# A change to a kernel

A Trainium2 kernel in raw Bass. Each change is traced through the code before it is run; then its result is given, and at the end why.

## The inputs

From the reference program:

~~~python
kernel_name = 'mk_flamingo_gated_d2_seqx_r8_8bfa4c'
~~~

The reference program's inputs, by name, type and shape:

~~~text
x: float32 [4, 256, 256]
ctx_512: float32 [4, 256, 64]
g_xattn: float32 [2]
g_ffn: float32 [2]
L0_xattn_W_k: float32 [64, 64]
L0_xattn_b_k: float32 [64]
L0_xattn_ln_gamma: float32 [256]
L0_xattn_ln_beta: float32 [256]
L0_ffn_gate_w: float32 [1024, 256]
L0_ffn_gate_b: float32 [1024]
L0_ffn_val_w: float32 [1024, 256]
L0_ffn_val_b: float32 [1024]
L0_ffn_out_w: float32 [256, 1024]
L0_ffn_out_b: float32 [256]
L1_xattn_Wq: float32 [2048, 256]
L1_xattn_w_kc_q: float32 [16, 128, 192]
L1_xattn_w_kc_kv: float32 [16, 128, 64]
L1_xattn_W_qr: float32 [16, 192, 64]
L1_xattn_W_kr: float32 [16, 64, 64]
L1_xattn_Wo: float32 [256, 2048]
L1_ffn_gating_w: float32 [256, 8]
L1_ffn_w1: float32 [8, 256, 1024]
L1_ffn_b1: float32 [8, 1024]
L1_ffn_w2: float32 [8, 1024, 256]
L1_ffn_b2: float32 [8, 256]
~~~

## The kernel

This version passes the check below. Parts that the changes do not touch are left out, as marked.

~~~python
from contextlib import ExitStack
import numpy as np
import concourse.bass as bass
from concourse import mybir
ALU = mybir.AluOpType
ACT = mybir.ActivationFunctionType
AX = mybir.AxisListType
F32 = mybir.dt.float32
F16 = mybir.dt.float16
BF16 = mybir.dt.bfloat16
U32 = mybir.dt.uint32
P = 128
B, S, D = 4, 256, 256
T = B * S
NT = T // P
TPB = S // P
KC = D // P
DC = 64
FH = 4 * D
NH, HK, DCQ = 16, 128, 192
HALF = DCQ // 2
G = 4
NG = NH // G
QT = G * HALF // P
NGB = B * NG
NHB = B * NH
NE, TOPK, EH = 8, 2, 1024
MH = EH // P
CAP = -(-T * TOPK * 5 // (NE * 4))
SLOTS = NE * CAP
RW = 2 * D + 2 * (1 + NE)
WS = 64.0
MAGIC = 12582912.0
PASSES = ((0, 0), (0, 1), (1, 0))
TURN = (0, 2, 1, 3)
def program(nc, A, out):
    ctx = ExitStack()
    with ctx:
        def sb(name, shape, dt=F32):
            return ctx.enter_context(nc.sbuf_tensor(name, shape, dt))
        def sem(name):
            return ctx.enter_context(nc.semaphore(name))
        def carve(arena, kb):
            at = [0]
            def take(shape, dt=F32):
                n = int(np.prod(shape)) * (4 if dt in (F32, U32) else 2) // 4
                a = arena[:, at[0]:at[0] + n]
                at[0] += n
                assert at[0] <= kb * 256, (at[0], kb)
                if dt != F32:
                    a = a.bitcast(dt)
                if len(shape) == 2:
                    a = a.rearrange("p (a b) -> p a b", a=shape[0])
                if len(shape) == 3:
                    a = a.rearrange("p (a b c) -> p a b c", a=shape[0], b=shape[1])
                return a
            return take
        psum = ctx.enter_context(nc.psum_tensor("psum", [P, 8 * 512], F32))
        bank = [psum[:, 512 * i:512 * i + 512] for i in range(8)]
# ... lines 60 to 62 left out
        identf = sb("identf", [P, P])
        ident16 = sb("ident16", [P, P], F16)
# ... lines 65 to 75 left out
        mhalf = sb("mhalf", [P, NT])
        magic = sb("magic", [P, 1])
        rstd = sb("rstd", [P, NT])
        lp = carve(sb("lp", [P, 74 * 256]), 74)
        yt_f = lp([KC, T])
        yth = yt_f[:, 0, :].bitcast(F16).rearrange("p (a b) -> p a b", a=KC)
        ytl = yt_f[:, 1, :].bitcast(F16).rearrange("p (a b) -> p a b", a=KC)
# ... lines 83 to 86 left out
        tabs = lp([2 * QT * 2 * S])
        cosq, sinq = [tabs[:, i * 2 * QT * S:(i + 1) * 2 * QT * S].rearrange("p (a b) -> p a b", a=QT) for i in range(2)]
        kvt = [lp([T], F16) for _ in range(2)]
        kvr = [lp([NT, DC], F16) for _ in range(2)]
        lw = sb("lw", [P, 34 * 256])
        se = sb("se", [P, 69 * 256])
        w0 = carve(lw, 34)
# ... lines 94 to 118 left out
        qT = w1([2, D], BF16)
        fo = w1([D])
        w2 = carve(lw, 34)
        raw = w2([2, 512])
        t1 = w2([2, 512])
        t2 = w2([2, 512])
        rope = w2([QT, 512])
        qz = [w2([2, 512], F16) for _ in range(2)]
        e_sb = w2([2, 512])
        at = [w2([2, 512], F16) for _ in range(2)]
        cxn = w2([512])
        ct = [w2([512], F16) for _ in range(2)]
        kvdup = raw.rearrange("p a b -> p (a b)").rearrange("p (t j d) -> p t j d", t=NT, j=2)
        nmax = sb("nmax", [P, 2, TPB])
        esum = sb("esum", [P, 2, TPB, G])
        rsum = sb("rsum", [P, 2, TPB, G])
        kcos = sb("kcos", [P, TPB, DC])
        ksin = sb("ksin", [P, TPB, DC])
        s1 = carve(se, 69)
# ... lines 138 to 168 left out
        rows = rows_w.bitcast(F16).rearrange("p (t c) -> p t c", t=NT)
# ... lines 170 to 172 left out
        yt4 = s3([KC, S])
# ... lines 174 to 185 left out
        gwt = sb("gwt", [P, KC, NE])
        trib = sb("trib", [P, P], BF16)
        onesb = sb("onesb", [P, P], BF16)
# ... lines 189 to 212 left out
        buf_d = nc.dram_tensor("dispatch", (SLOTS + P, RW // 2), U32).ap()
# ... lines 214 to 233 left out
        v_kr, p_kr, a_kr, v_krl = sem("v_kr"), sem("p_kr"), sem("a_kr"), sem("v_krl")
        p_qb, v_t1, v_t2, g_rope = sem("p_qb"), sem("v_t1"), sem("v_t2"), sem("g_rope")
        p_qz, a_qz, v_qz = sem("p_qz"), sem("a_qz"), sem("v_qz")
        p_sc, v_max, a_exp, p_at, a_at, v_at, p_cx = (sem("p_sc"), sem("v_max"), sem("a_exp"), sem("p_at"),
                                                     sem("a_at"), sem("v_at"), sem("p_cx"))
        v_norm, p_ct, a_ct, v_ct, p_out = sem("v_norm"), sem("p_ct"), sem("a_ct"), sem("v_ct"), sem("p_out")
        v_y3, g_row, p_yT3, a_yT3, p_lg = sem("v_y3"), sem("g_row"), sem("p_yT3"), sem("a_yT3"), sem("p_lg")
        v_el, a_el, v_oh, p_pos, v_idx, v_meta = sem("v_el"), sem("a_el"), sem("v_oh"), sem("p_pos"), sem("v_idx"), sem("v_meta")
# ... lines 242 to 244 left out
        UD = 5 * FH // 8
        NCONST = 16 * 14
        KB = 3 * NG + NH // 2
        NSET = KB + 8
# ... lines 249 to 257 left out
            return bk, st, [m[:, :, :, g * G * HALF + 2 * P:(g + 1) * G * HALF] for m in m1]
        def tiles_at(n):
            g, h = n // G, n % G
            return [c for c in {2: [QT * (g + 2)], 3: [QT * (g + 2) + 1, QT * (g + 2) + 2]}.get(h, []) if c < QT * NGB]
        def routed(n, at):
            return [n // NH - 1] if n >= NH and n % NH == at else []
        def tile_bank(c):
            return bank[(0, 1, 0)[c % QT]]
        def pair_of(b):
            return slice(TPB * b, TPB * b + TPB)
        block = ctx.enter_context(nc.Block())
# ... lines 269 to 330 left out
        def _(pool):
            chain = [0]
            def link(ins):
                chain[0] += 1
                ins.then_inc(c_pool, 1)
                pool.wait_ge(c_pool, chain[0])
# ... lines 337 to 341 left out
            def inv_std(a, b, stat, src, ve, dst, eps):
                link(nc.gpsimd.tensor_scalar(ve[:, a:b], src[:, a:b, 1], eps, None, ALU.add))
                nc.gpsimd.tensor_tensor(dst[:, a:b], ve[:, a:b], mhalf[:, a:b], ALU.pow).then_inc(stat, 1)
# ... lines 345 to 359 left out
            def set_low(u):
                pool.wait_ge(a_set, u + 1)
                _, src, dst = unit(u)
                nc.gpsimd.tensor_tensor(dst[1], src, dst[0], ALU.subtract).then_inc(g_set, 1)
# ... lines 364 to 369 left out
            def rows_std(b):
                pool.wait_ge(s_stat, 3 + b)
                inv_std(TPB * b, TPB * b + TPB, s_rstd, mv, vareps, rstd, 1e-5)
# ... lines 373 to 381 left out
            def rotate(c):
                pool.wait_ge(v_t2, 2 * c + 2)
                pool.wait_ge(v_t1, c + 1)
                if c >= QT:
                    pool.wait_ge(p_qz, c // QT)
                nc.gpsimd.tensor_tensor(rope[:, c % QT, :], t1[:, c % 2, :], t2[:, c % 2, :], ALU.add)\
                    .then_inc(g_rope, 1)
            def route_std(b):
                pool.wait_ge(s_stat, 3 + B + b)
                inv_std(TPB * b, TPB * b + TPB, s_rstd, mv, vareps, rstd, 1e-5)
            def route_rows(b):
                for t in (TPB * b, TPB * b + 1):
                    pool.wait_ge(v_y3, t + 1)
                    link(nc.gpsimd.tensor_copy(rows[:, t, 0:D], y_sb[:, t, :]))
                    nc.gpsimd.tensor_tensor(rows[:, t, D:2 * D], y_sb[:, t, :], rows[:, t, 0:D], ALU.subtract)\
                        .then_inc(g_row, 1)
            def route_out(b):
                pool.wait_ge(v_idx, b + 1)
                pool.wait_ge(g_row, TPB * (b + 1))
                if b == 0:
                    pool.wait_ge(d_zero, 16 * (SLOTS // (2 * CAP)))
                for i in range(TPB * TOPK * b, TPB * TOPK * (b + 1)):
                    nc.gpsimd.indirect_dma_start(
                        out=buf_d[:, :], out_offset=bass.IndirectOffsetOnAxis(ap=scat[:, i:i + 1], axis=0),
                        in_=rows_u[:, i // TOPK, :], in_offset=None).then_inc(d_scat, 16)
            for c in range(2 * QT):
                rotate(c)
            for n in range(NHB):
                for c in tiles_at(n):
                    rotate(c)
                for b in routed(n, 3):
                    route_std(b)
                for b in routed(n, 4):
                    route_rows(b)
                for b in routed(n, 13):
                    route_out(b)
            route_std(B - 1)
            route_rows(B - 1)
            route_out(B - 1)
            def add_rows(e, i):
                k = 3 * e + i
                w = min(P, CAP - P * i)
                pool.wait_ge(v_oe, k + 1)
                if k == 0:
                    pool.wait_ge(d_out, 16 * B)
# ... lines 427 to 444 left out
        def _(act):
            A_ = nc.scalar.activation
# ... lines 447 to 527 left out
                A_(yth[:, :, b * S:(b + 1) * S], bank[b % 2][:, :].rearrange("p (a b) -> p a b", a=KC), ACT.Copy)\
                    .then_inc(a_yT2, 1)
            act.wait_ge(v_kr, 2)
            A_(kvr[0], kvdup[:, :, 0, :], ACT.Copy).then_inc(a_kr, 1)
            for i in range(2):
                act.wait_ge(p_kr, i + 1)
                A_(kvt[0][:, 512 * i:512 * i + 512], bank[2 + i][:, :], ACT.Copy).then_inc(a_kr, 1)
            def qz_high(g):
                act.wait_ge(p_qz, g + 1)
                if g >= 2:
                    act.wait_ge(p_sc, G * (g - 1))
                A_(qz[0][:, g % 2, :].rearrange("p (a b) -> p a b", a=2), qz_ps, ACT.Copy).then_inc(a_qz, 1)
            def exps(n):
                g, h = n // G, n % G
                act.wait_ge(v_max, n + 1)
                if n >= 2:
                    act.wait_ge(p_at, n - 1)
                if h == 0 and g >= 2:
                    act.wait_ge(v_norm, g - 1)
                for st in range(TPB):
                    A_(e_sb[:, n % 2, st * S:(st + 1) * S], bank[3 + n % 2][:, st * S:(st + 1) * S], ACT.Exp,
                       bias=nmax[:, n % 2, st:st + 1], accum_out=esum[:, g % 2, st, TURN[h]:TURN[h] + 1]).then_inc(a_exp, 1)
            def at_high(n):
                act.wait_ge(p_at, n + 1)
                if n >= 2:
                    act.wait_ge(p_cx, n - 1)
                A_(at[0][:, n % 2, :], bank[5][:, :], ACT.Copy).then_inc(a_at, 1)
            def ct_high(g):
                act.wait_ge(p_ct, g + 1)
                if g >= 1:
                    act.wait_ge(p_out, g)
                A_(ct[0], bank[2][:, :], ACT.Copy).then_inc(a_ct, 1)
            def split_high(k):
                e, q = k // 4, k % 4
                act.wait_ge(d_e, 32 * (e + 1))
                if e >= 2:
                    act.wait_ge(p_oe, 3 * (e - 1))
                A_(we[q // 2][0][:, e % 2, (q % 2) * EH:(q % 2 + 1) * EH],
                   eraw[:, q // 2, (q % 2) * EH:(q % 2 + 1) * EH], ACT.Copy, scale=WS).then_inc(a_we, 1)
            def route_turned(b):
                act.wait_ge(p_yT3, b + 1)
                if b >= 1:
                    act.wait_ge(p_lg, b)
                A_(yt4, bank[0][:, :].rearrange("p (a b) -> p a b", a=KC), ACT.Copy).then_inc(a_yT3, 1)
            def route_exp(b):
                act.wait_ge(v_el, b + 1)
                A_(el[:, pair_of(b), :], el[:, pair_of(b), :], ACT.Exp).then_inc(a_el, 1)
            qz_high(0)
            exps(0)
            for n in range(NHB):
                g, h = n // G, n % G
                at_high(n)
                if n + 1 < NHB:
                    exps(n + 1)
                if h == 1 and g + 1 < NGB:
                    qz_high(g + 1)
                if h == 2 and g >= 1:
                    ct_high(g - 1)
                if n in (24, 28, 32, 36):
                    split_high((n - 24) // 4)
                for b in routed(n, 5):
                    route_turned(b)
                for b in routed(n, 10):
                    route_exp(b)
# ... lines 592 to 612 left out
        def _(dve):
            V = nc.vector
            chain = [0]
            def link(ins):
                chain[0] += 1
                ins.then_inc(c_dve, 1)
                dve.wait_ge(c_dve, chain[0])
            def normed(t, sig):
                V.tensor_scalar(y_sb[:, t, :], x_sb[:, t, :], mv[:, t, 0:1], rstd[:, t:t + 1],
                                ALU.subtract, ALU.mult).then_inc(sig, 1)
# ... lines 623 to 772 left out
            for j in range(2):
                V.tensor_copy(kt[:, :, j, :], ctx_n[:, :, :]).then_inc(v_kr, 1)
            norm_rows(B - 1)
            for b in range(B):
                dve.wait_ge(a_yT2, b + 1)
                V.tensor_tensor(ytl[:, :, b * S:(b + 1) * S], bank[b % 2][:, :].rearrange("p (a b) -> p a b", a=KC),
                                yth[:, :, b * S:(b + 1) * S], ALU.subtract).then_inc(v_yT2, 1)
            dve.wait_ge(a_kr, 1)
            V.tensor_tensor(kvr[1], kt[:, :, 0, :], kvr[0], ALU.subtract).then_inc(v_krl, 1)
            for i in range(2):
                dve.wait_ge(a_kr, i + 2)
                V.tensor_tensor(kvt[1][:, 512 * i:512 * i + 512], bank[2 + i][:, :],
                                kvt[0][:, 512 * i:512 * i + 512], ALU.subtract).then_inc(v_krl, 1)
            V.tensor_scalar(tgx1[:, :], tgx[:, 1:2], 1.0 / WS, None, ALU.mult)
            dve.wait_ge(d_t, 32)
            dve.wait_ge(v_krl, 3)
            def turn(c):
                dve.wait_ge(p_qb, c + 1)
                if c >= 2:
                    dve.wait_ge(g_rope, c - 1)
                r = tile_bank(c).rearrange("p (h s) -> p h s", h=2)
                sn = sinq[:, c % QT, :].rearrange("p (h s) -> p h s", h=2)
                o = t2[:, c % 2, :].rearrange("p (h s) -> p h s", h=2)
                V.tensor_tensor(o[:, 0, :], r[:, 1, :], sn[:, 0, :], ALU.mult).then_inc(v_t2, 1)
                V.tensor_tensor(o[:, 1, :], r[:, 0, :], sn[:, 1, :], ALU.mult).then_inc(v_t2, 1)
                V.tensor_tensor(t1[:, c % 2, :], tile_bank(c)[:, :], cosq[:, c % QT, :], ALU.mult).then_inc(v_t1, 1)
            def qz_low(g):
                dve.wait_ge(a_qz, g + 1)
                hi, lo = [q[:, g % 2, :].rearrange("p (a b) -> p a b", a=2) for q in qz]
                V.tensor_tensor(lo, qz_ps, hi, ALU.subtract).then_inc(v_qz, 1)
            def maxima(n):
                dve.wait_ge(p_sc, n + 1)
                if n >= 2:
                    dve.wait_ge(a_exp, TPB * (n - 1))
                V.tensor_reduce(nmax[:, n % 2, :], bank[3 + n % 2][:, :].rearrange("p (a b) -> p a b", a=TPB),
                                AX.X, ALU.max, negate=True).then_inc(v_max, 1)
            def at_low(n):
                dve.wait_ge(a_at, n + 1)
                V.tensor_tensor(at[1][:, n % 2, :], bank[5][:, :], at[0][:, n % 2, :], ALU.subtract).then_inc(v_at, 1)
            def norm(g):
                dve.wait_ge(a_exp, TPB * G * (g + 1))
                rs = rsum[:, g % 2].rearrange("p a b -> p (a b)")
                link(V.reciprocal(rs, esum[:, g % 2].rearrange("p a b -> p (a b)")))
                dve.wait_ge(p_cx, G * (g + 1))
                if g >= 1:
                    dve.wait_ge(p_ct, g)
                V.tensor_tensor(cxn.rearrange("p (a b) -> p a b", b=DC),
                                bank[6][:, :].rearrange("p (a b) -> p a b", b=DC),
                                rs.unsqueeze(2).broadcast_to([P, TPB * G, DC]), ALU.mult).then_inc(v_norm, 1)
            def ct_low(g):
                dve.wait_ge(a_ct, g + 1)
                V.tensor_tensor(ct[1], bank[2][:, :], ct[0], ALU.subtract).then_inc(v_ct, 1)
            def update(b):
                dve.wait_ge(p_out, NG * (b + 1))
                ts = slice(TPB * b, TPB * b + TPB)
                V.scalar_tensor_tensor(x_sb[:, ts, :], bank[7][:, :].rearrange("p (a b) -> p a b", a=TPB), tgx1[:, 0:1],
# ... lines 829 to 835 left out
            def route_stats(b):
                dve.wait_ge(s_upd, 2 * NT + b + 1)
                stats_of(b)
# ... lines 839 to 842 left out
            def route_logits(b):
                ts = pair_of(b)
                dve.wait_ge(p_lg, b + 1)
                lg = bank[0][:, 0:TPB * NE].rearrange("p (a b) -> p a b", a=TPB)
                link(V.tensor_reduce(mx[:, ts], lg, AX.X, ALU.max))
                V.tensor_tensor(el[:, ts, :], lg, mx[:, ts].unsqueeze(2).broadcast_to([P, TPB, NE]), ALU.subtract)\
                    .then_inc(v_el, 1)
# ... lines 850 to 880 left out
            def route_place(b):
                ts = pair_of(b)
                js = slice(TPB * TOPK * b, TPB * TOPK * (b + 1))
                dve.wait_ge(p_pos, b + 1)
                cnt = bank[0][:, 0:TPB * NE].rearrange("p (a b) -> p a b", a=TPB)
                for k in range(TOPK):
                    ins = V.tensor_tensor(pr[:, ts, k, :], cnt, oh[:, ts, k, :], ALU.mult)
                link(ins)
# ... lines 889 to 893 left out
                                            ALU.subtract, ALU.mult))
                V.tensor_scalar(scat[:, js], sl2[:, ts, :].rearrange("p a b -> p (a b)"), spare[:, 0:1], None, ALU.add)\
                    .then_inc(v_idx, 1)
            for g in range(2):
                for c in range(QT * g, QT * g + QT):
                    turn(c)
                if g == 0:
                    qz_low(0)
            maxima(0)
            maxima(1)
            for n in range(NHB):
                g, h = n // G, n % G
                if n % 2 == 1 and n + 1 < NHB:
                    maxima(n + 1)
                at_low(n)
                if h == 0 and g >= 1:
                    norm(g - 1)
                if n % 2 == 1 and n + 2 < NHB:
                    maxima(n + 2)
                for c in tiles_at(n):
                    turn(c)
                if h == 1 and g + 1 < NGB:
                    qz_low(g + 1)
                if h == 2 and g >= 1:
                    ct_low(g - 1)
                if h == 3 and g >= 1 and g % NG == 0:
# ... lines 920 to 980 left out
        def _(pe):
            M = nc.tensor.matmul
            TR = nc.tensor.transpose
# ... lines 984 to 1129 left out
            def queries(c):
                g, t = c // QT, c % QT
                b, col = g // NG, (g % NG) * G * HALF + t * P
                if c == 0:
                    pe.wait_ge(v_yT2, B)
                    pe.wait_ge(g_set, KB)
                if t == 1 and g >= 1:
                    pe.wait_ge(v_qz, g)
                if t == 0 and c >= 1:
                    pe.wait_ge(v_t1, c)
                if t == 2:
                    pe.wait_ge(v_t1, c - 1)
                for half in range(2):
                    n = 0
                    for a, w in PASSES:
                        for kc in range(KC):
                            ins = M(tile_bank(c)[:, half * S:(half + 1) * S], m1[w][:, kc, half, col:col + P],
                                    (yth, ytl)[a][:, kc, b * S:(b + 1) * S], start=(n == 0), stop=(n == 5))
                            n += 1
                ins.then_inc(p_qb, 1)
            def latent(g):
                pe.wait_ge(g_rope, QT * (g + 1))
                if g == 0:
                    pe.wait_ge(a_set, NSET)
                    pe.wait_ge(v_krl, 3)
                if g >= 1:
                    pe.wait_ge(v_qz, g)
                if g >= 3:
                    pe.wait_ge(v_ct, g - 2)
                x, y = bank[1], bank[2]
                for half in range(2):
                    z = zp[:, (g % NG) * 2 + half, :]
                    cols = slice(half * S, (half + 1) * S)
                    for t, po in ((0, 0), (1, DC)):
                        M(x[po:po + DC, 0:S], z[0:DC, t * DC:(t + 1) * DC], rope[0:DC, t, cols],
                          start=(half == 0), stop=False, skip_group_check=True)
                        M(y[po:po + DC, 0:S], z[DC:P, t * DC:(t + 1) * DC], rope[DC:P, t, cols],
                          start=(half == 0), stop=False, skip_group_check=True)
                for half in range(2):
                    z = zp[:, (g % NG) * 2 + half, :]
                    cols = slice(half * S, (half + 1) * S)
                    M(x[:, 0:S], z[0:DC, P:2 * P], rope[0:DC, 2, cols], start=False, stop=(half == 1),
                      skip_group_check=True)
                    ins = M(y[:, 0:S], z[DC:P, P:2 * P], rope[DC:P, 2, cols], start=False, stop=(half == 1),
                            skip_group_check=True)
                ins.then_inc(p_qz, 1)
            def scores(p):
                g, pair = p // 2, p % 2
                b = g // NG
                if pair == 0:
                    pe.wait_ge(v_qz, g + 1)
                if p >= 1:
                    pe.wait_ge(a_exp, TPB * 2 * p)
                for st in range(TPB):
                    col = pair * S + st * P
                    for i, (a, w) in enumerate(PASSES):
                        done = st == TPB - 1 and i == 2
                        top = M(bank[3][:, st * S:(st + 1) * S], qz[a][0:DC, g % 2, col:col + P],
                                kvt[w][0:DC, b * S:(b + 1) * S], start=(i == 0), stop=(i == 2))
                        if done:
                            top.then_inc(p_sc, 1)
                        low = M(bank[4][:, st * S:(st + 1) * S], qz[a][DC:P, g % 2, col:col + P],
                                kvt[w][DC:P, b * S:(b + 1) * S], start=(i == 0), stop=(i == 2))
                        if done:
                            low.then_inc(p_sc, 1)
            def turn_scores(n):
                pe.wait_ge(a_exp, TPB * (n + 1))
                if n >= 1:
                    pe.wait_ge(v_at, n)
                for st in range(TPB):
                    for lt in range(TPB):
                        ins = TR(bank[5][:, lt * S + st * P:lt * S + (st + 1) * P],
                                 e_sb[:, n % 2, st * S + lt * P:st * S + (lt + 1) * P], identf[:, :])
                ins.then_inc(p_at, 1)
            def context(n):
                g, h, b = n // G, n % G, n // NH
                at64 = TURN[h] * DC
                pe.wait_ge(v_at, n + 1)
                if h == 0 and g >= 1:
                    pe.wait_ge(v_norm, g)
                for st in range(TPB):
                    k = 0
                    for lt in range(TPB):
                        for a, w in PASSES:
                            ins = M(bank[6][:, st * S + at64:st * S + at64 + DC],
                                    at[a][:, n % 2, lt * S + st * P:lt * S + (st + 1) * P],
                                    kvr[w][:, TPB * b + lt, :], start=(k == 0), stop=(k == 5))
                            k += 1
                ins.then_inc(p_cx, 1)
            def turn_context(g):
                pe.wait_ge(v_norm, g + 1)
                pe.wait_ge(v_qz, min(g + 3, NGB))
                for st in range(TPB):
                    for pair in range(2):
                        ins = TR(bank[2][:, pair * S + st * P:pair * S + (st + 1) * P],
                                 cxn[:, st * S + pair * P:st * S + (pair + 1) * P], identf[:, :])
                ins.then_inc(p_ct, 1)
            def project(g):
                b = g // NG
                pe.wait_ge(v_ct, g + 1)
                if g % NG == 0 and b >= 1:
                    pe.wait_ge(s_upd, 2 * NT + b)
                for pair in range(2):
                    for a, w in PASSES:
                        for st in range(TPB):
                            first = g % NG == 0 and pair == 0 and (a, w) == (0, 0)
                            last = g % NG == NG - 1 and pair == 1 and (a, w) == PASSES[-1]
                            ins = M(bank[7][:, st * S:(st + 1) * S], ct[a][:, pair * S + st * P:pair * S + (st + 1) * P],
                                    nn[w][:, 2 * (g % NG) + pair, :], start=(first and st == 0), stop=last,
                                    skip_group_check=True)
                ins.then_inc(p_out, 1)
            def route_turn(b):
                pe.wait_ge(v_y3, TPB * (b + 1))
                pe.wait_ge(v_t1, min(QT * (NG * (b + 1) + 3), QT * NGB))
                for it in range(TPB):
                    for kc in range(KC):
                        ins = TR(bank[0][:, kc * S + it * P:kc * S + (it + 1) * P],
                                 y_sb[:, TPB * b + it, kc * P:(kc + 1) * P], identf[:, :])
                ins.then_inc(p_yT3, 1)
            def route_logits(b):
                pe.wait_ge(a_yT3, b + 1)
                pe.wait_ge(v_t1, min(QT * (NG * (b + 1) + 4), QT * NGB))
                for t in range(TPB):
                    for kc in range(KC):
                        ins = M(bank[0][:, t * NE:(t + 1) * NE], yt4[:, kc, t * P:(t + 1) * P], gwt[:, kc, :],
                                start=(kc == 0), stop=(kc == KC - 1))
                ins.then_inc(p_lg, 1)
            def route_count(b):
                pe.wait_ge(v_oh, b + 1)
                pe.wait_ge(v_t1, min(QT * (NG * (b + 1) + 5), QT * NGB))
                oh2 = ohs[:, :, :].rearrange("p a b -> p (a b)")
                t0 = TPB * b
                M(bank[0][:, 0:TPB * NE], trib[:, :], oh2[:, t0 * NE:(t0 + TPB) * NE], start=True, stop=False,
                  skip_group_check=True)
                for j in range(t0):
                    M(bank[0][:, 0:TPB * NE], onesb[:, :], oh2[:, j * NE:(j + TPB) * NE], start=False, stop=False,
                      skip_group_check=True)
                M(bank[0][:, NE:2 * NE], onesb[:, :], oh2[:, 0:NE], start=False, stop=True,
                  skip_group_check=True).then_inc(p_pos, 1)
            for g in range(2):
                for c in range(QT * g, QT * g + QT):
                    queries(c)
                if g == 0:
                    latent(0)
            scores(0)
            for n in range(NHB):
                g, h = n // G, n % G
                if n % 2 == 1 and n + 1 < NHB:
                    scores((n + 1) // 2)
                turn_scores(n)
                if n >= 1:
                    context(n - 1)
                for b in routed(n, 6):
                    pe.wait_ge(a_yT3, b + 1)
                for b in routed(n, 10):
                    pe.wait_ge(v_el, b + 1)
                for b in routed(n, 14):
                    pe.wait_ge(v_idx, b + 1)
                for c in tiles_at(n):
                    queries(c)
                if h == 1 and g + 1 < NGB:
                    latent(g + 1)
                if h == 2 and g >= 1:
                    turn_context(g - 1)
                if h == 3 and g >= 1:
                    project(g - 1)
                for b in routed(n, 5):
                    route_turn(b)
                for b in routed(n, 8):
                    route_logits(b)
                for b in routed(n, 12):
                    route_count(b)
            context(NHB - 1)
            turn_context(NGB - 1)
# ... lines 1304 to 1353 left out
def tables():
# ... lines 1355 to 1361 left out
    at = np.concatenate([np.arange(2 * P) % DC, DC + np.arange(P) % (HALF - DC)])
    both = [np.stack([t[:, at].T, t[:, at + HALF].T], axis=1) for t in (cos, sin)]
    cosq, sinq = [(b.reshape(QT, P, 2 * S).transpose(1, 0, 2) / np.float32(WS)).astype(np.float32) for b in both]
    ks, kc = rot(S, DC)
# ... lines 1366 to 1370 left out
    return {
# ... lines 1372 to 1374 left out
        "iota8": np.tile(np.arange(NE, dtype=np.float32), (P, 1)),
    }
def kernel(**inputs):
# ... lines 1378 to 1383 left out
        for hh in range(G):
# ... lines 1385 to 1407 left out
    for name, v in arrays.items():
        v = np.ascontiguousarray(v)
        feeds[f"in_{name}"] = v
        aps[name] = nc.dram_tensor(f"in_{name}", v.shape, mybir.dt.from_np(v.dtype), kind="ExternalInput").ap()
    out = nc.dram_tensor("out_x", (T + CAP, D), F32, kind="ExternalOutput").ap()
# ... lines 1413 to 1416 left out
~~~

## The check

Each version is built for the chip and then run in the instruction-level simulator with its race detector on. The run must end, and the outputs must be finite and agree with the reference within bounds. A version can fail by a data race, a semaphore race, a deadlock, NaN or inf, wrong values, a read of memory that it has not written, or a refusal by the build. The simulator fills memory that was never written with NaN and refuses most reads of bytes that still belong to an earlier tile.

## Change 1, to the kernel above

~~~diff
--- before.py
+++ after.py
@@ -33,6 +33,7 @@
 MAGIC = 12582912.0
 PASSES = ((0, 0), (0, 1), (1, 0))
 TURN = (0, 2, 1, 3)
+DA = DC + 1
 def program(nc, A, out):
     ctx = ExitStack()
     with ctx:
@@ -76,7 +77,7 @@
         mhalf = sb("mhalf", [P, NT])
         magic = sb("magic", [P, 1])
         rstd = sb("rstd", [P, NT])
-        lp = carve(sb("lp", [P, 74 * 256]), 74)
+        lp = carve(sb("lp", [P, 75 * 256]), 75)
         yt_f = lp([KC, T])
         yth = yt_f[:, 0, :].bitcast(F16).rearrange("p (a b) -> p a b", a=KC)
         ytl = yt_f[:, 1, :].bitcast(F16).rearrange("p (a b) -> p a b", a=KC)
@@ -87,7 +88,7 @@
         tabs = lp([2 * QT * 2 * S])
         cosq, sinq = [tabs[:, i * 2 * QT * S:(i + 1) * 2 * QT * S].rearrange("p (a b) -> p a b", a=QT) for i in range(2)]
         kvt = [lp([T], F16) for _ in range(2)]
-        kvr = [lp([NT, DC], F16) for _ in range(2)]
+        kvr = [lp([NT, DC + 2], F16) for _ in range(2)]
         lw = sb("lw", [P, 34 * 256])
         se = sb("se", [P, 69 * 256])
         w0 = carve(lw, 34)
@@ -119,19 +120,19 @@
         qT = w1([2, D], BF16)
         fo = w1([D])
         w2 = carve(lw, 34)
-        raw = w2([2, 512])
+        raw = w2([1024])
         t1 = w2([2, 512])
         t2 = w2([2, 512])
         rope = w2([QT, 512])
         qz = [w2([2, 512], F16) for _ in range(2)]
         e_sb = w2([2, 512])
-        at = [w2([2, 512], F16) for _ in range(2)]
+        at_lo = w2([4, 512], F16)
+        at = [raw.bitcast(F16).rearrange("p (a b) -> p a b", a=4), at_lo]
         cxn = w2([512])
         ct = [w2([512], F16) for _ in range(2)]
-        kvdup = raw.rearrange("p a b -> p (a b)").rearrange("p (t j d) -> p t j d", t=NT, j=2)
-        nmax = sb("nmax", [P, 2, TPB])
-        esum = sb("esum", [P, 2, TPB, G])
-        rsum = sb("rsum", [P, 2, TPB, G])
+        kvdup = raw.rearrange("p (t j d) -> p t j d", t=NT, j=2)
+        nmax = sb("nmax", [P, 2, 2, TPB], F16)
+        rsum = sb("rsum", [P, 2, TPB * G])
         kcos = sb("kcos", [P, TPB, DC])
         ksin = sb("ksin", [P, TPB, DC])
         s1 = carve(se, 69)
@@ -234,8 +235,8 @@
         v_kr, p_kr, a_kr, v_krl = sem("v_kr"), sem("p_kr"), sem("a_kr"), sem("v_krl")
         p_qb, v_t1, v_t2, g_rope = sem("p_qb"), sem("v_t1"), sem("v_t2"), sem("g_rope")
         p_qz, a_qz, v_qz = sem("p_qz"), sem("a_qz"), sem("v_qz")
-        p_sc, v_max, a_exp, p_at, a_at, v_at, p_cx = (sem("p_sc"), sem("v_max"), sem("a_exp"), sem("p_at"),
-                                                     sem("a_at"), sem("v_at"), sem("p_cx"))
+        p_sc, v_max, p_st, a_exp, a_at, g_at, p_cx = (sem("p_sc"), sem("v_max"), sem("p_st"), sem("a_exp"),
+                                                     sem("a_at"), sem("g_at"), sem("p_cx"))
         v_norm, p_ct, a_ct, v_ct, p_out = sem("v_norm"), sem("p_ct"), sem("a_ct"), sem("v_ct"), sem("p_out")
         v_y3, g_row, p_yT3, a_yT3, p_lg = sem("v_y3"), sem("g_row"), sem("p_yT3"), sem("a_yT3"), sem("p_lg")
         v_el, a_el, v_oh, p_pos, v_idx, v_meta = sem("v_el"), sem("a_el"), sem("v_oh"), sem("p_pos"), sem("v_idx"), sem("v_meta")
@@ -258,11 +259,13 @@
             return bk, st, [m[:, :, :, g * G * HALF + 2 * P:(g + 1) * G * HALF] for m in m1]
         def tiles_at(n):
             g, h = n // G, n % G
-            return [c for c in {2: [QT * (g + 2)], 3: [QT * (g + 2) + 1, QT * (g + 2) + 2]}.get(h, []) if c < QT * NGB]
+            return [c for c in ([QT * (g + 2) + h] if h < QT else []) if c < QT * NGB]
         def routed(n, at):
             return [n // NH - 1] if n >= NH and n % NH == at else []
         def tile_bank(c):
-            return bank[(0, 1, 0)[c % QT]]
+            return bank[7] if c < 2 * QT and c % 2 == 1 else bank[0]
+        def score_bank(k):
+            return bank[3 + k % 3]
         def pair_of(b):
             return slice(TPB * b, TPB * b + TPB)
         block = ctx.enter_context(nc.Block())
@@ -404,16 +407,26 @@
                     nc.gpsimd.indirect_dma_start(
                         out=buf_d[:, :], out_offset=bass.IndirectOffsetOnAxis(ap=scat[:, i:i + 1], axis=0),
                         in_=rows_u[:, i // TOPK, :], in_offset=None).then_inc(d_scat, 16)
+            def at_low(n):
+                pool.wait_ge(a_at, n + 1)
+                if n >= 4:
+                    pool.wait_ge(p_cx, n - 3)
+                nc.gpsimd.tensor_tensor(at[1][:, n % 4, :], e_sb[:, n % 2, :], at[0][:, n % 4, :], ALU.subtract)\
+                    .then_inc(g_at, 1)
             for c in range(2 * QT):
                 rotate(c)
+            at_low(0)
+            at_low(1)
             for n in range(NHB):
+                if n + 2 < NHB:
+                    at_low(n + 2)
                 for c in tiles_at(n):
                     rotate(c)
                 for b in routed(n, 3):
                     route_std(b)
                 for b in routed(n, 4):
                     route_rows(b)
-                for b in routed(n, 13):
+                for b in routed(n, 14):
                     route_out(b)
             route_std(B - 1)
             route_rows(B - 1)
@@ -528,30 +541,27 @@
                 A_(yth[:, :, b * S:(b + 1) * S], bank[b % 2][:, :].rearrange("p (a b) -> p a b", a=KC), ACT.Copy)\
                     .then_inc(a_yT2, 1)
             act.wait_ge(v_kr, 2)
-            A_(kvr[0], kvdup[:, :, 0, :], ACT.Copy).then_inc(a_kr, 1)
+            A_(kvr[0][:, :, 0:DC], kvdup[:, :, 0, :], ACT.Copy).then_inc(a_kr, 1)
             for i in range(2):
                 act.wait_ge(p_kr, i + 1)
                 A_(kvt[0][:, 512 * i:512 * i + 512], bank[2 + i][:, :], ACT.Copy).then_inc(a_kr, 1)
             def qz_high(g):
                 act.wait_ge(p_qz, g + 1)
                 if g >= 2:
-                    act.wait_ge(p_sc, G * (g - 1))
+                    act.wait_ge(p_st, G * (g - 1))
                 A_(qz[0][:, g % 2, :].rearrange("p (a b) -> p a b", a=2), qz_ps, ACT.Copy).then_inc(a_qz, 1)
             def exps(n):
-                g, h = n // G, n % G
-                act.wait_ge(v_max, n + 1)
+                act.wait_ge(p_st, n + 1)
+                if n == 0:
+                    act.wait_ge(v_krl, 3)
                 if n >= 2:
-                    act.wait_ge(p_at, n - 1)
-                if h == 0 and g >= 2:
-                    act.wait_ge(v_norm, g - 1)
-                for st in range(TPB):
-                    A_(e_sb[:, n % 2, st * S:(st + 1) * S], bank[3 + n % 2][:, st * S:(st + 1) * S], ACT.Exp,
-                       bias=nmax[:, n % 2, st:st + 1], accum_out=esum[:, g % 2, st, TURN[h]:TURN[h] + 1]).then_inc(a_exp, 1)
+                    act.wait_ge(g_at, n - 1)
+                A_(e_sb[:, n % 2, :], score_bank(4 * (n // 2) + 2 + n % 2)[:, :], ACT.Exp).then_inc(a_exp, 1)
             def at_high(n):
-                act.wait_ge(p_at, n + 1)
-                if n >= 2:
-                    act.wait_ge(p_cx, n - 1)
-                A_(at[0][:, n % 2, :], bank[5][:, :], ACT.Copy).then_inc(a_at, 1)
+                act.wait_ge(a_exp, n + 1)
+                if n >= 4:
+                    act.wait_ge(p_cx, n - 3)
+                A_(at[0][:, n % 4, :], e_sb[:, n % 2, :], ACT.Copy).then_inc(a_at, 1)
             def ct_high(g):
                 act.wait_ge(p_ct, g + 1)
                 if g >= 1:
@@ -573,19 +583,25 @@
                 act.wait_ge(v_el, b + 1)
                 A_(el[:, pair_of(b), :], el[:, pair_of(b), :], ACT.Exp).then_inc(a_el, 1)
             qz_high(0)
+            qz_high(1)
             exps(0)
+            exps(1)
+            at_high(0)
+            at_high(1)
             for n in range(NHB):
                 g, h = n // G, n % G
-                at_high(n)
-                if n + 1 < NHB:
-                    exps(n + 1)
-                if h == 1 and g + 1 < NGB:
-                    qz_high(g + 1)
+                if n % 2 == 0 and n + 2 < NHB:
+                    exps(n + 2)
+                    exps(n + 3)
+                    at_high(n + 2)
+                    at_high(n + 3)
+                if h == 3 and g + 2 < NGB:
+                    qz_high(g + 2)
                 if h == 2 and g >= 1:
                     ct_high(g - 1)
                 if n in (24, 28, 32, 36):
                     split_high((n - 24) // 4)
-                for b in routed(n, 5):
+                for b in routed(n, 7):
                     route_turned(b)
                 for b in routed(n, 10):
                     route_exp(b)
@@ -778,7 +794,8 @@
                 V.tensor_tensor(ytl[:, :, b * S:(b + 1) * S], bank[b % 2][:, :].rearrange("p (a b) -> p a b", a=KC),
                                 yth[:, :, b * S:(b + 1) * S], ALU.subtract).then_inc(v_yT2, 1)
             dve.wait_ge(a_kr, 1)
-            V.tensor_tensor(kvr[1], kt[:, :, 0, :], kvr[0], ALU.subtract).then_inc(v_krl, 1)
+            V.memset(kvr[0][:, :, DC:DA], 1.0)
+            V.tensor_tensor(kvr[1][:, :, 0:DC], kt[:, :, 0, :], kvr[0][:, :, 0:DC], ALU.subtract).then_inc(v_krl, 1)
             for i in range(2):
                 dve.wait_ge(a_kr, i + 2)
                 V.tensor_tensor(kvt[1][:, 512 * i:512 * i + 512], bank[2 + i][:, :],
@@ -800,25 +817,28 @@
                 dve.wait_ge(a_qz, g + 1)
                 hi, lo = [q[:, g % 2, :].rearrange("p (a b) -> p a b", a=2) for q in qz]
                 V.tensor_tensor(lo, qz_ps, hi, ALU.subtract).then_inc(v_qz, 1)
-            def maxima(n):
-                dve.wait_ge(p_sc, n + 1)
-                if n >= 2:
-                    dve.wait_ge(a_exp, TPB * (n - 1))
-                V.tensor_reduce(nmax[:, n % 2, :], bank[3 + n % 2][:, :].rearrange("p (a b) -> p a b", a=TPB),
-                                AX.X, ALU.max, negate=True).then_inc(v_max, 1)
-            def at_low(n):
-                dve.wait_ge(a_at, n + 1)
-                V.tensor_tensor(at[1][:, n % 2, :], bank[5][:, :], at[0][:, n % 2, :], ALU.subtract).then_inc(v_at, 1)
+            def maxima(p):
+                for k in range(2):
+                    dve.wait_ge(p_sc, 2 * p + k + 1)
+                    if p >= 2:
+                        dve.wait_ge(p_st, 2 * (p - 1))
+                    V.tensor_reduce(nmax[:, p % 2, k, :], score_bank(4 * p + k).rearrange("p (a b) -> p a b", a=TPB),
+                                    AX.X, ALU.max, negate=True).then_inc(v_max, 1)
             def norm(g):
-                dve.wait_ge(a_exp, TPB * G * (g + 1))
-                rs = rsum[:, g % 2].rearrange("p a b -> p (a b)")
-                link(V.reciprocal(rs, esum[:, g % 2].rearrange("p a b -> p (a b)")))
                 dve.wait_ge(p_cx, G * (g + 1))
+                rs = rsum[:, g % 2, :]
+                six = bank[6][:, 0:6 * DA].rearrange("p (a h d) -> p a h d", a=TPB, h=3)
+                two = bank[1][:, S:S + 2 * DA].rearrange("p (a d) -> p a d", a=TPB)
+                rs6 = rs[:, 0:6].rearrange("p (a h) -> p a h", a=TPB)
+                V.reciprocal(rs6, six[:, :, :, DC])
+                link(V.reciprocal(rs[:, 6:8], two[:, :, DC]))
                 if g >= 1:
                     dve.wait_ge(p_ct, g)
-                V.tensor_tensor(cxn.rearrange("p (a b) -> p a b", b=DC),
-                                bank[6][:, :].rearrange("p (a b) -> p a b", b=DC),
-                                rs.unsqueeze(2).broadcast_to([P, TPB * G, DC]), ALU.mult).then_inc(v_norm, 1)
+                o = cxn.rearrange("p (a h d) -> p a h d", a=TPB, h=G)
+                V.tensor_tensor(o[:, :, 0:3, :], six[:, :, :, 0:DC], rs6.unsqueeze(3).broadcast_to([P, TPB, 3, DC]),
+                                ALU.mult)
+                V.tensor_tensor(o[:, :, 3, :], two[:, :, 0:DC], rs[:, 6:8].unsqueeze(2).broadcast_to([P, TPB, DC]),
+                                ALU.mult).then_inc(v_norm, 1)
             def ct_low(g):
                 dve.wait_ge(a_ct, g + 1)
                 V.tensor_tensor(ct[1], bank[2][:, :], ct[0], ALU.subtract).then_inc(v_ct, 1)
@@ -843,7 +863,7 @@
             def route_logits(b):
                 ts = pair_of(b)
                 dve.wait_ge(p_lg, b + 1)
-                lg = bank[0][:, 0:TPB * NE].rearrange("p (a b) -> p a b", a=TPB)
+                lg = bank[2][:, 0:TPB * NE].rearrange("p (a b) -> p a b", a=TPB)
                 link(V.tensor_reduce(mx[:, ts], lg, AX.X, ALU.max))
                 V.tensor_tensor(el[:, ts, :], lg, mx[:, ts].unsqueeze(2).broadcast_to([P, TPB, NE]), ALU.subtract)\
                     .then_inc(v_el, 1)
@@ -882,7 +902,7 @@
                 ts = pair_of(b)
                 js = slice(TPB * TOPK * b, TPB * TOPK * (b + 1))
                 dve.wait_ge(p_pos, b + 1)
-                cnt = bank[0][:, 0:TPB * NE].rearrange("p (a b) -> p a b", a=TPB)
+                cnt = bank[2][:, 0:TPB * NE].rearrange("p (a b) -> p a b", a=TPB)
                 for k in range(TOPK):
                     ins = V.tensor_tensor(pr[:, ts, k, :], cnt, oh[:, ts, k, :], ALU.mult)
                 link(ins)
@@ -894,26 +914,24 @@
                                             ALU.subtract, ALU.mult))
                 V.tensor_scalar(scat[:, js], sl2[:, ts, :].rearrange("p a b -> p (a b)"), spare[:, 0:1], None, ALU.add)\
                     .then_inc(v_idx, 1)
-            for g in range(2):
-                for c in range(QT * g, QT * g + QT):
-                    turn(c)
-                if g == 0:
-                    qz_low(0)
+            for c in range(QT):
+                turn(c)
+            qz_low(0)
             maxima(0)
+            for c in range(QT, 2 * QT):
+                turn(c)
+            qz_low(1)
             maxima(1)
             for n in range(NHB):
                 g, h = n // G, n % G
-                if n % 2 == 1 and n + 1 < NHB:
-                    maxima(n + 1)
-                at_low(n)
+                if n % 2 == 1 and n + 3 < NHB:
+                    maxima(n // 2 + 2)
                 if h == 0 and g >= 1:
                     norm(g - 1)
-                if n % 2 == 1 and n + 2 < NHB:
-                    maxima(n + 2)
                 for c in tiles_at(n):
                     turn(c)
-                if h == 1 and g + 1 < NGB:
-                    qz_low(g + 1)
+                if h == 3 and g + 2 < NGB:
+                    qz_low(g + 2)
                 if h == 2 and g >= 1:
                     ct_low(g - 1)
                 if h == 3 and g >= 1 and g % NG == 0:
@@ -1133,11 +1151,9 @@
                 if c == 0:
                     pe.wait_ge(v_yT2, B)
                     pe.wait_ge(g_set, KB)
-                if t == 1 and g >= 1:
-                    pe.wait_ge(v_qz, g)
-                if t == 0 and c >= 1:
+                if c >= 2 * QT:
                     pe.wait_ge(v_t1, c)
-                if t == 2:
+                elif c >= 2:
                     pe.wait_ge(v_t1, c - 1)
                 for half in range(2):
                     n = 0
@@ -1173,47 +1189,63 @@
                     ins = M(y[:, 0:S], z[DC:P, P:2 * P], rope[DC:P, 2, cols], start=False, stop=(half == 1),
                             skip_group_check=True)
                 ins.then_inc(p_qz, 1)
-            def scores(p):
+            def max_scores(p):
                 g, pair = p // 2, p % 2
                 b = g // NG
                 if pair == 0:
                     pe.wait_ge(v_qz, g + 1)
                 if p >= 1:
-                    pe.wait_ge(a_exp, TPB * 2 * p)
+                    pe.wait_ge(v_max, 2 * p)
+                    pe.wait_ge(a_exp, 2 * p - 1)
                 for st in range(TPB):
                     col = pair * S + st * P
                     for i, (a, w) in enumerate(PASSES):
                         done = st == TPB - 1 and i == 2
-                        top = M(bank[3][:, st * S:(st + 1) * S], qz[a][0:DC, g % 2, col:col + P],
+                        top = M(score_bank(4 * p)[:, st * S:(st + 1) * S], qz[a][0:DC, g % 2, col:col + P],
                                 kvt[w][0:DC, b * S:(b + 1) * S], start=(i == 0), stop=(i == 2))
                         if done:
                             top.then_inc(p_sc, 1)
-                        low = M(bank[4][:, st * S:(st + 1) * S], qz[a][DC:P, g % 2, col:col + P],
+                        low = M(score_bank(4 * p + 1)[:, st * S:(st + 1) * S], qz[a][DC:P, g % 2, col:col + P],
                                 kvt[w][DC:P, b * S:(b + 1) * S], start=(i == 0), stop=(i == 2))
                         if done:
                             low.then_inc(p_sc, 1)
-            def turn_scores(n):
-                pe.wait_ge(a_exp, TPB * (n + 1))
-                if n >= 1:
-                    pe.wait_ge(v_at, n)
-                for st in range(TPB):
+            def turned_scores(p):
+                g, pair = p // 2, p % 2
+                b = g // NG
+                pe.wait_ge(v_max, 2 * p + 2)
+                if p >= 1:
+                    pe.wait_ge(a_exp, 2 * p)
+                sides = (score_bank(4 * p + 2), score_bank(4 * p + 3))
+                cols = slice(pair * S, (pair + 1) * S)
+                for lt in range(TPB):
+                    keys = slice(b * S + lt * P, b * S + (lt + 1) * P)
+                    for i, (a, w) in enumerate(PASSES):
+                        for k in range(2):
+                            rows = slice(k * DC, (k + 1) * DC)
+                            M(sides[k][:, lt * S:(lt + 1) * S], kvt[w][rows, keys], qz[a][rows, g % 2, cols],
+                              start=(i == 0), stop=False, skip_group_check=True)
+                for k in range(2):
                     for lt in range(TPB):
-                        ins = TR(bank[5][:, lt * S + st * P:lt * S + (st + 1) * P],
-                                 e_sb[:, n % 2, st * S + lt * P:st * S + (lt + 1) * P], identf[:, :])
-                ins.then_inc(p_at, 1)
+                        for st in range(TPB):
+                            ins = M(sides[k][:, lt * S + st * P:lt * S + (st + 1) * P],
+                                    nmax[:, p % 2, k, st:st + 1].broadcast_to([P, P]), ident16[:, :],
+                                    start=False, stop=True, skip_group_check=True)
+                    ins.then_inc(p_st, 1)
             def context(n):
                 g, h, b = n // G, n % G, n // NH
-                at64 = TURN[h] * DC
-                pe.wait_ge(v_at, n + 1)
+                hh = TURN[h]
+                pe.wait_ge(g_at, n + 1)
                 if h == 0 and g >= 1:
                     pe.wait_ge(v_norm, g)
                 for st in range(TPB):
+                    at65 = (st * 3 + hh) * DA if hh < 3 else S + st * DA
                     k = 0
                     for lt in range(TPB):
                         for a, w in PASSES:
-                            ins = M(bank[6][:, st * S + at64:st * S + at64 + DC],
-                                    at[a][:, n % 2, lt * S + st * P:lt * S + (st + 1) * P],
-                                    kvr[w][:, TPB * b + lt, :], start=(k == 0), stop=(k == 5))
+                            d = DC if w else DA
+                            ins = M(bank[6 if hh < 3 else 1][:, at65:at65 + d],
+                                    at[a][:, n % 4, lt * S + st * P:lt * S + (st + 1) * P],
+                                    kvr[w][:, TPB * b + lt, 0:d], start=(k == 0), stop=(k == 5), skip_group_check=True)
                             k += 1
                 ins.then_inc(p_cx, 1)
             def turn_context(g):
@@ -1240,7 +1272,7 @@
                 ins.then_inc(p_out, 1)
             def route_turn(b):
                 pe.wait_ge(v_y3, TPB * (b + 1))
-                pe.wait_ge(v_t1, min(QT * (NG * (b + 1) + 3), QT * NGB))
+                pe.wait_ge(v_t1, min(QT * (NG * (b + 1) + 4), QT * NGB))
                 for it in range(TPB):
                     for kc in range(KC):
                         ins = TR(bank[0][:, kc * S + it * P:kc * S + (it + 1) * P],
@@ -1248,56 +1280,60 @@
                 ins.then_inc(p_yT3, 1)
             def route_logits(b):
                 pe.wait_ge(a_yT3, b + 1)
-                pe.wait_ge(v_t1, min(QT * (NG * (b + 1) + 4), QT * NGB))
+                pe.wait_ge(v_qz, min(NG * (b + 1) + 4, NGB))
                 for t in range(TPB):
                     for kc in range(KC):
-                        ins = M(bank[0][:, t * NE:(t + 1) * NE], yt4[:, kc, t * P:(t + 1) * P], gwt[:, kc, :],
+                        ins = M(bank[2][:, t * NE:(t + 1) * NE], yt4[:, kc, t * P:(t + 1) * P], gwt[:, kc, :],
                                 start=(kc == 0), stop=(kc == KC - 1))
                 ins.then_inc(p_lg, 1)
             def route_count(b):
                 pe.wait_ge(v_oh, b + 1)
-                pe.wait_ge(v_t1, min(QT * (NG * (b + 1) + 5), QT * NGB))
+                pe.wait_ge(v_qz, min(NG * (b + 1) + 5, NGB))
                 oh2 = ohs[:, :, :].rearrange("p a b -> p (a b)")
                 t0 = TPB * b
-                M(bank[0][:, 0:TPB * NE], trib[:, :], oh2[:, t0 * NE:(t0 + TPB) * NE], start=True, stop=False,
+                M(bank[2][:, 0:TPB * NE], trib[:, :], oh2[:, t0 * NE:(t0 + TPB) * NE], start=True, stop=False,
                   skip_group_check=True)
                 for j in range(t0):
-                    M(bank[0][:, 0:TPB * NE], onesb[:, :], oh2[:, j * NE:(j + TPB) * NE], start=False, stop=False,
+                    M(bank[2][:, 0:TPB * NE], onesb[:, :], oh2[:, j * NE:(j + TPB) * NE], start=False, stop=False,
                       skip_group_check=True)
-                M(bank[0][:, NE:2 * NE], onesb[:, :], oh2[:, 0:NE], start=False, stop=True,
+                M(bank[2][:, NE:2 * NE], onesb[:, :], oh2[:, 0:NE], start=False, stop=True,
                   skip_group_check=True).then_inc(p_pos, 1)
-            for g in range(2):
-                for c in range(QT * g, QT * g + QT):
-                    queries(c)
-                if g == 0:
-                    latent(0)
-            scores(0)
+            for c in range(QT):
+                queries(c)
+            latent(0)
+            for c in range(QT, 2 * QT):
+                queries(c)
+            max_scores(0)
+            latent(1)
+            turned_scores(0)
+            max_scores(1)
             for n in range(NHB):
                 g, h = n // G, n % G
-                if n % 2 == 1 and n + 1 < NHB:
-                    scores((n + 1) // 2)
-                turn_scores(n)
+                if n % 2 == 0 and n + 2 < NHB:
+                    turned_scores(n // 2 + 1)
+                if n % 2 == 1 and n + 3 < NHB:
+                    max_scores(n // 2 + 2)
                 if n >= 1:
                     context(n - 1)
-                for b in routed(n, 6):
+                for b in routed(n, 8):
                     pe.wait_ge(a_yT3, b + 1)
+                for c in tiles_at(n):
+                    queries(c)
+                if h == 3 and g + 2 < NGB:
+                    latent(g + 2)
                 for b in routed(n, 10):
                     pe.wait_ge(v_el, b + 1)
                 for b in routed(n, 14):
                     pe.wait_ge(v_idx, b + 1)
-                for c in tiles_at(n):
-                    queries(c)
-                if h == 1 and g + 1 < NGB:
-                    latent(g + 1)
                 if h == 2 and g >= 1:
                     turn_context(g - 1)
                 if h == 3 and g >= 1:
                     project(g - 1)
-                for b in routed(n, 5):
+                for b in routed(n, 7):
                     route_turn(b)
-                for b in routed(n, 8):
+                for b in routed(n, 9):
                     route_logits(b)
-                for b in routed(n, 12):
+                for b in routed(n, 13):
                     route_count(b)
             context(NHB - 1)
             turn_context(NGB - 1)
~~~

### Trace

1. The diff in order.
 - `DA = 65`; the `lp` arena grows from 74 to 75 KiB; `kvr` rows grow from 64 to 66 columns.
 - `raw` becomes flat. `at[0]` overlays `raw` in four slots, `at_lo` has four slots, `nmax` is F16 with two sides, `esum` goes.
 - Semaphores `p_at`, `v_at` go; `p_st`, `g_at` come.
 - `tiles_at` takes one tile each at h = 0, 1, 2. `tile_bank` uses banks 0 and 7. `score_bank(k)` is bank 3 + k % 3.
 - Pool gains `at_low`; `route_out` moves to 14.
 - ACT: whole-bank `exps` without bias, `at_high` from `e_sb`, `qz_high` two groups ahead.
 - DVE: memset of the ones column, `maxima` per pair, `norm` dividing by column 64 of banks 6 and 1, routing reads on bank 2.
 - PE: `max_scores`, `turned_scores`, a 65-wide `context`, routing on bank 2, new loop order.

2. Space in `w2`, in words: raw 1024, t1 1024, t2 1024, rope 1536, qz 1024, e_sb 1024, at_lo 1024, cxn 512, ct 512. The sum is 8704 = 34 * 256, which fits exactly. In `lp` each `kvr` is 8 * 66 / 2 = 264 words against 256, 16 more in all, within the added 256. The SBUF total cannot be formed from the printed lines.

3. Who fills column 64 of `kvr[0]`? `V.memset(kvr[0][:, :, DC:DA], 1.0)` comes after `a_kr >= 1` and before three DVE increments of `v_krl`. PE waits `v_krl >= 3` in `latent(0)`, before any `context`. Column 65 is never read. The low half is read only to column 63, through `d = DC if w else DA`. That is closed.

4. Is `at[0]` over `raw` safe? The readers of `kvdup` are ACT's own copy, the transposes behind `p_kr` and DVE's subtraction into `kvr[1]`, the first to raise `v_krl`. `exps(0)` waits `v_krl >= 3`, which follows both `p_kr` steps, so `at_high(0)` comes later.

5. Score banks. Pair p uses offsets p and p+1 (mod 3) for maxima, p+2 and p for turned scores.
 - p = 0: max in 3, 4; turned in 5, 3. Bank 3 is reused after `v_max >= 2`.
 - p = 1: max in 4, 5. Bank 4 needs `v_max >= 2`; bank 5 needs `exps(0)`, and the wait is `a_exp >= 1`. Turned in 3, 4: bank 3 needs `exps(1)`, and the wait is `a_exp >= 2`; bank 4 needs `v_max >= 3`, and the wait is `v_max >= 4`.
 - The last pair, p = 31, asks for `v_max >= 64` and `a_exp >= 62`, both reached before it.

 These reuses are ordered.

6. Reuse of `e_sb`, `at` and `nmax`. `exps(2)` overwrites slot 0 after `g_at >= 1`; ACT's own earlier copy precedes it. `at_high(4)` and `at_low(4)` wait `p_cx >= 1`, so `context(0)` has read slot 0. `maxima(2)` waits `p_st >= 2`, so turned pair 0 has consumed `nmax` slot 0. Each count is produced by an earlier trip, so no cycle appears.

7. What do the flags do in `turned_scores`? For each `lt` the score matmuls run three passes with

 `start=(i == 0), stop=False`

 into `sides[k][:, lt*S:(lt+1)*S]`. Only after both `lt` values does the second loop add the negated maximum with

 `nmax[:, p % 2, k, st:st + 1].broadcast_to([P, P]), ident16[:, :], start=False`.

 The product is right: out[key, query] = nmax[query], so the addition should give score minus maximum. F16 rounding of the maximum cancels in the normalisation.

 Follow `sides[0]` at p = 0, bank 5.
 - `lt = 0, i = 0`: start clears the bank and writes columns 0:256 with bits set. `i = 1, 2` add.
 - `lt = 1, i = 0`: start targets columns 256:512 of the same bank, all 128 partitions. The Trainium skill's PSUM page states that `first_mm` clears the written-bits of the whole 2 KiB bank on every quadrant written. The data in columns 0:256 stays but its bits become clear. `i = 1, 2` add into 256:512.
 - Second loop, `lt = 0, st = 0`: start=False onto columns 0:128 with clear bits, so it overwrites. `st = 1` overwrites 128:256 likewise.
 - `lt = 1`: bits are set, so the maximum is added properly.

 Could `skip_group_check` rescue this? It names only a check; the flags still execute. Does the passing code depend on the bank-wide clear? `project` uses `start=(first and st == 0)`, so its `st = 1` columns rely on that clear at each new batch. The clear is therefore bank-wide here too.

 Result: for keys 0 to 127 of every batch, ACT takes exp(-max) instead of exp(score - max), for every head and pair. Those 128 keys get one constant weight, regardless of score. The ones column sums the same wrong weights, so the quotient is finite and wrong.

8. Flags in `context`. Each region starts with the 65-wide pass and finishes its six matmuls before the next start, so bits lost afterwards do not matter. The h = 3 head goes to bank 1 from column 256.

9. Bank 1 is shared with `latent`. At n = 4g+3 PE runs `latent(g+2)`; ACT and DVE then read it through `qz_ps`, whose definition is left out. At n = 4g+4 `context(4g+3)` writes bank 1 after waits on `v_max >= 4g+8`, `a_exp >= 4g+6` and `g_at >= 4g+4`. DVE issues `maxima(2g+3)` before `qz_low(g+2)`, so none of these covers that read. Columns differ (0:256 against 256 up), but the bank is one. `project` and `turned_scores` matmuls lie between, but none of them waits for that read: a likely bank conflict.

10. `norm`. `norm(g)` reads banks 6 and 1 after `p_cx >= 4(g+1)`, and `context(4g+4)` waits `v_norm >= g+1`. The two reciprocals are followed by one linked wait on the later, and both inputs are PSUM with one tensor each. Each multiply has one PSUM input.

11. Routing on bank 2. `route_logits` at 9 is read before the `v_el` wait at 10, ahead of `turn_context` at h = 2 and `latent` at 11. `route_count` at 13 is followed by `v_idx` at 14, before `turn_context`. Parts of `route_place` are unseen, but its bank read is printed and precedes `v_idx`.

12. Weighing: the cleared bits in step 7 occur on every schedule, at the first `turned_scores`, and corrupt half the keys of every head. The unordered bank 1 access of step 9 ranks second. The values stay finite, since exp(-max) is bounded for ordinary scores and the sum is positive. The forecast is an output that is finite and disagrees with the reference.

Verdict before the run: it gives wrong values (chance of passing: 5 in 100).

### Result

The version deadlocked.

~~~text
DeadlockException: Deadlock detected!
simulate(): machine quiescent with 43 timeline(s) still parked — deadlock:
  core 0 I-1252: parked on SemWait { wait: SyncWait { sync_type: semaphore, id: 178, ant_name: Some("p_qz"), wait_mode: sem_ge_imm, wait_value: Some(2), wait_reg: None }, receive_overhead_ns: 8 }
  core 0 I-2464: parked on SemWait { wait: SyncWait { sync_type: semaphore, id: 181, ant_name: Some("p_sc"), wait_mode: sem_ge_imm, wait_value: Some(1), wait_reg: None }, receive_overhead_ns: 7 }
  core 0 I-289: parked on SemWait { wait: SyncWait { sync_type: semaphore, id: 176, ant_name: Some("v_t2"), wait_mode: sem_ge_imm, wait_value: Some(8), wait_reg: None }, receive_overhead_ns: 8 }
  core 0 I-4332: parked on SemWait { wait: SyncWait { sync_type: semaphore, id: 175, ant_name: Some("v_t1"), wait_mode: sem_ge_imm, wait_value: Some(4), wait_reg: None }, receive_overhead_ns: 29 }
[cut]
~~~

## Trying a fix

The PE line waits for `v_t1` 4: `queries(5)` asks for `c - 1` turns before tile 5 reuses bank 7. DVE, after `turn(0)` to `turn(2)`, has `v_t1` at 3 and sits in `maxima(0)` on `p_sc` 1. Only `max_scores(0)` raises `p_sc`, and PE issues it after `queries(5)`: a cycle. Pool's `rotate(3)` (`v_t2` 8) and ACT's `qz_high(1)` (`p_qz` 2) follow from it. The change put `maxima(0)` before turns 3 to 5. DVE must turn tile 3 first; moving that one call keeps the new PE order. Two faults that the trace found remain: step 7's repeated bank clear, cured by one start per bank, and step 9's bank 1 reads, cured by a `v_qz` wait before the fourth head's context.

~~~diff
--- before.py
+++ after.py
@@ -918,7 +918,7 @@
                 turn(c)
             qz_low(0)
-            maxima(0)
             for c in range(QT, 2 * QT):
                 turn(c)
+            maxima(0)
             qz_low(1)
             maxima(1)
@@ -1224,5 +1224,5 @@
                             rows = slice(k * DC, (k + 1) * DC)
                             M(sides[k][:, lt * S:(lt + 1) * S], kvt[w][rows, keys], qz[a][rows, g % 2, cols],
-                              start=(i == 0), stop=False, skip_group_check=True)
+                              start=(lt == 0 and i == 0), stop=False, skip_group_check=True)
                 for k in range(2):
                     for lt in range(TPB):
@@ -1236,4 +1236,6 @@
                 hh = TURN[h]
                 pe.wait_ge(g_at, n + 1)
+                if h == 3:
+                    pe.wait_ge(v_qz, min(g + 3, NGB))
                 if h == 0 and g >= 1:
                     pe.wait_ge(v_norm, g)
~~~

Turns 3 to 5 need only tiles, rope slots and `latent(0)`, so `queries(5)` passes and `max_scores(0)` then frees `maxima(0)`. With one start per bank, the second key half overwrites clear bits and the first half keeps its set bits for the maxima. The added wait counts `qz_low(g + 2)`, issued one trip earlier, after `latent(g + 2)`, so it closes no cycle. Left-out routing order, early bank users and the SBUF total remain the main risks. Chance of passing: 72 in 100.

The patched version passed the check.

The pass confirms that the patched prologues finish; it was not run on a chip. It does not prove the `start` and `v_qz` hunks, which no run tested alone. The patch cures the deadlock and gives up `maxima(0)` ahead of turns 3 to 5. "DVE must turn tile 3 first" is too strong: PE could instead issue `max_scores(0)` right after `latent(0)`.

## Why change 1 failed

The rule comes from the code: a wait holds everything behind it on its queue, so no engine may wait for a call that stands, directly or through other queues, behind its own wait. The earlier kernel was safe because DVE called `maxima(0)` after all six turns; `queries(5)` already asked for the same count through `if t == 2:`. A chip would hang too, since the Trainium skill's page on debugging hangs lists unsatisfiable semaphore waits as a cause.

The trace in hindsight. Steps 3, 5 and 7 followed single calls of the prologue, but no step set the reordered DVE and PE prologues side by side. Step 6 closed with "Each count is produced by an earlier trip, so no cycle appears", which covers the loop only. Setting `qz_low(0)`, `maxima(0)`, `turn(c)` beside `queries(c)`, `max_scores(0)`, and evaluating `pe.wait_ge(v_t1, c - 1)` at c = 5, finds the cycle.

Step 12 ranked the cleared bits as certain "on every schedule", but PE never reaches `turned_scores`. Step 7's reasoning agrees with the Trainium skill's PSUM page; its wrong values were not run. In the patched version `start=(lt == 0 and i == 0)` removes that fault. Step 9's bank 1 suspicion, also not run, is closed there by the wait at `h == 3`: `v_qz >= g + 3`, capped at `NGB`, orders `qz_low(g+2)`, hence ACT's earlier read, before `context(4g+3)`.

To carry over. When a change reorders calls on any engine, before a loop or inside it, write the queues involved side by side. Follow each wait to the call that raises its count, and on through the waits in front of that call; a path that leads back behind the first wait is a deadlock.
